# A change to a kernel

A Trainium2 kernel in raw Bass. Each change is traced through the code before it is run; then its result is given, and at the end why.

## The inputs

The reference program's inputs, by name, type and shape:

~~~text
L0_attn_hidden_states: float32 [2, 512, 512]
L0_attn_in_proj_w: float32 [18560, 512]
L0_attn_conv_w: float32 [10240, 1, 4]
L0_attn_conv_b: float32 [10240]
L0_attn_dt_bias: float32 [128]
L0_attn_A_log: float32 [128]
L0_attn_D: float32 [128]
L0_attn_norm_weight: float32 [8192]
L0_attn_out_proj_w: float32 [512, 8192]
L0_ffn_W: float32 [512, 512]
L0_ffn_b: float32 [512]
L0_ffn_A: float32 [64, 512]
L0_ffn_B: float32 [512, 64]
L0_ffn_gate_w: float32 [4, 512]
L0_ffn_gate_b: float32 [4]
~~~

## The kernel

This version passes the check below. Parts that the changes do not touch are left out, as marked.

~~~python
from contextlib import ExitStack
import numpy as np
import concourse.bass as bass
from concourse import mybir
F32 = mybir.dt.float32
F32R = mybir.dt.float32r
ALU = mybir.AluOpType
ACT = mybir.ActivationFunctionType
AXX = mybir.AxisListType.X
P = 128
NB, L, HID = 2, 512, 512
HEADS, HD, STATE, GROUPS, TAPS = 128, 64, 128, 8, 4
INTER = HEADS * HD
GN = GROUPS * STATE
KT = HID // P
NJ = L // P
NS = NJ - 1
STEPS = INTER // P
PER_GROUP = STEPS // GROUPS
EPS = 1e-5
RANKS = (8, 16, 32, 64)
MAXR = RANKS[-1]
NR = len(RANKS)
AG = MAXR + NR
UNITS = 2 * GROUPS + STEPS
# ... lines 26 to 47 left out
def mixer_kernel(nc, x, w_step, w_bc, w_dtag, w_out, par, headpar, w_ffn, w_b, b_ffn, b_gate, out):
    with ExitStack() as ctx:
# ... lines 50 to 55 left out
        ident = sb("ident", [P, P])
        causal = sb("causal", [P, P])
        ones = sb("ones", [P, 1])
# ... lines 59 to 69 left out
        ct = sb("ct", [P, GROUPS, L])
        btok = sb("btok", [P, GROUPS, NS, P])
# ... lines 72 to 83 left out
        ec_row = sb("ec_row", [P, 2, NS * P])
        mt = sb("mt", [P, 2, 2, L])
        cv = sb("cv", [P, 2, L])
        h2 = sb("h2", [P, 2, L])
        xt = sb("xt", [P, NJ, P])
        xd = sb("xd", [P, NS, P])
        S = sb("S", [P, NS, P])
        yo = sb("yo", [P, NS * P])
        tg = sb("tg", [P, L])
        sg = sb("sg", [P, 2, L])
        xg = sb("xg", [P, 2, L])
# ... lines 95 to 97 left out
        sqa = sb("sqa", [P, L])
        ms = sb("ms", [P, NJ])
# ... lines 100 to 122 left out
        seen = sb("seen", [P, NR, NJ])
        dab, dm, de = cs_row[:, 0, 0], cs_row[:, 0, 1], cs_row[:, 1, 0]
        dz, dw, dh, dden = sg[:, 0], sg[:, 1], tg[:, :], dab
        csT, dtT, ecT = xg[:, 0], xg[:, 1], tg[:, :]
        dec, dtd = yo[:, :], S[:, :, :].rearrange("p c k -> p (c k)")
        def bank(name):
# ... lines 129 to 135 stand in the diff
        ld_rawo = [sem(f"ld_rawo{i}") for i in range(2)]
        ld_cs = [sem(f"ld_cs{i}") for i in range(2)]
        ld_ec = [sem(f"ld_ec{i}") for i in range(2)]
        st_cs, st_out = sem("st_cs"), sem("st_out")
        pv, pa, pp, pe_ = sem("pro_dve"), sem("pro_act"), sem("pro_pool"), sem("pro_pe")
        a_ffn, p_ffn = sem("a_ffn"), sem("p_ffn")
        a_tap, a_th, a_tg, a_rl, a_ex, a_s1, a_xh, a_sq, a_wh, a_wn, a_woh, a_bt = (sem(n) for n in (
            "a_tap", "a_th", "a_tg", "a_rl", "a_ex", "a_s1", "a_xh", "a_sq", "a_wh", "a_wn", "a_woh", "a_bt"))
        p_wl, p_wol, p_xl, p_sqa, p_rr = (sem(n) for n in ("p_wl", "p_wol", "p_xl", "p_sqa", "p_rr"))
        v_tap, v_h2, v_x, v_xd, v_m, v_s, v_y1, v_off, v_add, v_xg, v_sg, v_g, v_ms, v_acc = (sem(n) for n in (
            "v_tap", "v_h2", "v_x", "v_xd", "v_m", "v_s", "v_y1", "v_off", "v_add", "v_xg", "v_sg", "v_g", "v_ms",
            "v_acc"))
        t_b, t_c, t_gm, t_bt, t_hs, t_g, t_t, t_st, t_d, t_off, t_out, t_ss = (sem(n) for n in (
            "t_b", "t_c", "t_gm", "t_bt", "t_hs", "t_g", "t_t", "t_st", "t_d", "t_off", "t_out", "t_ss"))
        def did(n, per=1, k=None):
            return n * per + (CR + (per if k is None else k))
        def landed(n):
            return 16 * (n // 2 + 1)
        def squares(b, m):
            return CR + (b * STEPS + m + 1) - (b * STEPS + m) // PER_GROUP - 1
# ... lines 156 to 158 left out
        def has(m):
            return 0 <= m < STEPS
# ... lines 161 to 164 left out
        def step(b, m):
            return b * LOADS + 1 + GROUPS + m
        def width(n):
            return KT * (P + AG) if n % LOADS == 0 else 2 * KT * P
        def chunk(c):
            return slice(P * c, P * (c + 1))
        block = ctx.enter_context(nc.Block())
        @block.sync
        def _(sp):
# ... lines 174 to 181 left out
            def load(n):
                r = n % LOADS
                src = w_dtag if r == 0 else w_bc[r - 1] if r <= GROUPS else w_step[r - 1 - GROUPS]
                sp.wait_ge(p_wl, did(n - 2))
                sp.dma_start(raw[:, n % 2, 0:width(n)], src).then_inc(ld_raw[n % 2], 16)
# ... lines 187 to 190 left out
            for b in range(NB):
                sp.wait_ge(t_d, did(b * STEPS - 1))
# ... lines 193 to 207 left out
                for m in range(-2, STEPS):
# ... lines 209 to 214 left out
                    if has(m + 1):
                        sp.wait_ge(a_ex, did(n - 1))
# ... lines 217 to 219 left out
                    if has(m):
                        sp.wait_ge(v_off, did(n - 2))
                        for h in range(2):
                            sp.dma_start(ec_row[HD * h:HD * (h + 1), m % 2, :],
                                         ec_dram[b, 2 * m + h:2 * m + h + 1, P:L].broadcast_to([HD, NS * P])) \
                                .then_inc(ld_ec[m % 2], 16)
            store(NB - 1)
            sp.wait_ge(st_out, NB * 16)
        @block.scalar
        def _(act):
            start(act, (a_tap, a_th, a_tg, a_rl, a_ex, a_s1, a_xh, a_sq, a_wh, a_wn, a_woh, a_bt))
            act.wait_ge(ld_const, 80)
            act.activation(nA[:, 0:1], hp[:, 1:2], ACT.Exp).then_inc(scaled, 1)
            def split_hi(n):
                act.wait_ge(ld_raw[n % 2], landed(n))
                act.activation(wh[:, n % 2, 0:width(n)], raw[:, n % 2, 0:width(n)], ACT.Copy).then_inc(a_wh, 1)
            def last_tap(un, u, src):
                act.wait_ge(v_h2, did(un - 2))
                act.activation(cv[:, u, :], src[:, :], ACT.Identity, bias=par_sb[:, un % UNITS, TAPS:TAPS + 1],
                               scale=par_sb[:, un % UNITS, TAPS - 1:TAPS]).then_inc(a_tap, 1)
            def tanh_conv(un, u, dst):
                act.wait_ge(v_tap, did(un, 3))
                act.activation(dst[:, :], cv[:, u, :], ACT.Tanh, scale=0.5).then_inc(a_th, 1)
            def rises(b, m, h):
                for j in range(NJ):
                    e = act.activation(mt[:, m % 2, h, chunk(j)], cs_row[:, m % 2, h, chunk(j)], ACT.Relu,
                                       bias=cs_tok[:, b, j, 2 * m + h:2 * m + h + 1], scale=-1.0)
                e.then_inc(a_rl, 1)
            def token_hi(b, j):
                act.wait_ge(pe_, b * PRO_PE + j + 1)
                act.activation(xTh[:, b, :, chunk(j)], bank_t[j % 2][:, :].rearrange("p (k t) -> p k t", k=KT),
                               ACT.Copy).then_inc(pa, 1)
            def split_ffn(b):
                act.wait_ge(ld_ffn, 16 * b + 16)
                act.wait_ge(t_g, did(b * STEPS - 1))
                act.activation(whf[b], raw_f, ACT.Copy).then_inc(a_ffn, 1)
            def take_b(b, g):
                act.wait_ge(t_bt, did(b * GROUPS + g))
                act.activation(btok[:, g], bo[3][:, 0:NS * P].rearrange("p (c k) -> p c k", c=NS),
                               ACT.Copy).then_inc(a_bt, 1)
            for b in range(NB):
# ... lines 261 to 268 left out
                act.activation(dab, bh[:, :], ACT.Abs, bias=hp[:, 0:1]).then_inc(pa, 1)
                act.wait_ge(pa, b * PRO_ACT + ACT_ABS)
                act.activation(de, dab, ACT.Exp, scale=-1.0).then_inc(pa, 1)
# ... lines 272 to 274 left out
                act.activation(ag[:, :, :].rearrange("p j c -> p (j c)"), bg[:, 0:NJ * AG], ACT.Copy).then_inc(pa, 1)
                split_hi(bc(b, 1))
                act.wait_ge(pv, b * PRO_DVE + PRO_DVE_SC)
                act.activation(ex[:, :, :], sc[:, :, :], ACT.Exp).then_inc(pa, 1)
                act.wait_ge(pv, b * PRO_DVE + PRO_DVE_CS)
                act.activation(ecT, csT, ACT.Exp).then_inc(pa, 1)
# ... lines 281 to 285 left out
                act.activation(uT, by[0:MAXR, :], ACT.Copy).then_inc(pa, 1)
                for g in range(GROUPS):
# ... lines 288 to 290 left out
                    last_tap(b * UNITS + 2 * g + 1, 1, bank_c[g % 2])
                    split_hi(bc(b, g + 2))
                    tanh_conv(b * UNITS + 2 * g, 0, bank_b[g % 2])
                    tanh_conv(b * UNITS + 2 * g + 1, 1, bank_c[g % 2])
                    if g >= 2:
                        take_b(b, g - 2)
                    if g == 4:
                        act.wait_ge(pe_, b * PRO_PE + PE_CS)
                        act.activation(cs_tok[:, b], bo[0][:, :].rearrange("p (j h) -> p j h", j=NJ), ACT.Copy)
                        act.activation(dt_tok[:, b], bo[1][:, :].rearrange("p (j h) -> p j h", j=NJ), ACT.Copy) \
                            .then_inc(pa, 1)
                    if g == 5:
                        act.wait_ge(pe_, b * PRO_PE + PE_TABD)
                        act.activation(dd_tok[:, b], bo[0][:, 0:NS * P].rearrange("p (j h) -> p j h", j=NS), ACT.Copy)
                        act.activation(cd_bc[:, b], bo[1][:, 0:(NS - 1) * P].rearrange("p (j h) -> p j h", j=NS - 1),
# ... lines 306 to 315 stand in the diff
                        else:
                            act.wait_ge(p_sqa, squares(b, m - 3))
                            act.activation(sq[:, :], xg[:, u, :], ACT.Square).then_inc(a_sq, 1)
                    if has(m):
# ... lines 320 to 358 stand in the diff
        @block.gpsimd
        def _(pool):
            start(pool, (p_wl, p_wol, p_xl, p_sqa, p_rr))
            pool.memset(ident[:, :], 0.0).then_inc(const_ok, 1)
            pool.memset(causal[:, :], 0.25).then_inc(const_ok, 1)
            pool.memset(ones[:, :], 1.0).then_inc(const_ok, 1)
# ... lines 365 to 367 left out
            pool.affine_select(out=ident[:, :], in_=ident[:, :], compare_op=ALU.not_equal, fill=1.0, base=0,
# ... lines 369 to 372 left out
            def scale_consts():
                pool.wait_ge(scaled, 1)
                pool.tensor_scalar(nA[:, 1:2], nA[:, 0:1], -1.0, 1.0, ALU.mult, ALU.mult).then_inc(scaled, 1)
# ... lines 376 to 379 left out
            def split_lo(n):
                pool.wait_ge(a_wh, did(n))
                for part in pieces(width(n)):
                    e = pool.tensor_tensor(wl[:, n % 2, part], raw[:, n % 2, part], wh[:, n % 2, part].bitcast(F32),
                                           ALU.subtract)
                e.then_inc(p_wl, 1)
            def rms(g):
                pool.wait_ge(v_ms, did(g))
                pool.tensor_tensor(rr[:, :], ms[:, :], minus_half[:, :], ALU.pow).then_inc(p_rr, 1)
# ... lines 389 to 391 left out
            for b in range(NB):
                if b == 0:
# ... lines 394 to 396 left out
                    split_lo(dtag(0))
# ... lines 398 to 401 left out
                if b == 0:
                    split_lo(bc(0, 0))
                pool.wait_ge(pv, b * PRO_DVE + PRO_DVE_XN)
                for j in range(NJ):
                    for part in pieces(HID):
                        e = pool.tensor_tensor(acc[:, b, j, part], acc[:, b, j, part], b_row[:, part], ALU.add)
                e.then_inc(pp, 1)
                for g in range(1, GROUPS):
# ... lines 410 to 418 stand in the diff
                                                   ALU.subtract)
                        e.then_inc(p_xl, 1)
                        if (m - 2) % PER_GROUP:
                            pool.wait_ge(a_sq, did(n - 2))
                            pool.wait_ge(p_sqa, squares(b, m - 3))
# ... lines 424 to 439 stand in the diff
            start(pe, (t_b, t_c, t_gm, t_bt, t_hs, t_g, t_t, t_st, t_d, t_off, t_out, t_ss))
            pe.wait_ge(const_ok, CONST)
            def three(dst, lhs, rhs, stop=True):
                pairs = [(lhs[a], rhs[c]) for a, c in ((0, 0), (0, 1), (1, 0))]
                for n, (a, c) in enumerate(pairs):
                    for k in range(KT):
                        mm = pe.matmul(dst, a(k), c(k), start=(n == 0 and k == 0),
                                       stop=(stop and n == 2 and k == KT - 1))
                return mm
            def weights(w, u, kind):
                return lambda k: w[:, u, (kind * KT + k) * P:(kind * KT + k + 1) * P]
            def tokens(t, b, j=None):
                return lambda k: t[:, b, k, :] if j is None else t[:, b, k, chunk(j)]
            def project(dst, b, u, kind):
                return three(dst[:, :], (weights(wh, u, kind), weights(wl, u, kind)), (tokens(xTh, b), tokens(xTl, b)))
            def turn_tokens(b, j):
                pe.wait_ge(pv, b * PRO_DVE + (PRO_DVE_VAR + j + 1 if j < 2 else PRO_DVE_XN + j - 1))
                for k in range(KT):
                    mm = pe.transpose(bank_t[j % 2][:, chunk(k)], xn[:, j, chunk(k)], ident[:, :])
                mm.then_inc(pe_, 1)
# ... lines 460 to 464 left out
            def project_ag(b):
                cols = lambda k: slice(KT * P + AG * k, KT * P + AG * (k + 1))
                for j in range(NJ):
                    mm = three(bg[:, AG * j:AG * (j + 1)], (tokens(xTh, b, j), tokens(xTl, b, j)),
                               tuple((lambda k, w=w: w[:, dtag(b) % 2, cols(k)]) for w in (wh, wl)))
                mm.then_inc(pe_, 1)
            def project_ffn(b):
                pe.wait_ge(p_ffn, b + 1)
                pe.wait_ge(v_acc, did(b * GROUPS - 1, NJ))
                for j in range(NJ):
                    mm = three(bo[j][:, :], (tokens(xTh, b, j), tokens(xTl, b, j)),
                               tuple((lambda k, w=w: w[:, HID * k:HID * (k + 1)]) for w in (whf[b], wlf[b])), stop=False)
                mm.then_inc(pe_, 1)
            def scores(b, g):
# ... lines 479 to 481 left out
                pe.wait_ge(v_h2, did(b * UNITS + 2 * g + 1))
                pe.wait_ge(v_g, did(n - 1))
                for j in range(NJ):
                    mm = pe.matmul(bo[2][:, chunk(j)], h2[:, u, chunk(j)], ct[:, g, chunk(j)], start=True, stop=True)
                mm.then_inc(t_gm, 1)
                pe.wait_ge(a_bt, did(n - 1))
                for c in range(NS):
                    mm = pe.transpose(bo[3][:, chunk(c)], h2[:, u, chunk(c)], ident[:, :])
                mm.then_inc(t_bt, 1)
            for b in range(NB):
                if b == 0:
                    for j in range(NJ):
                        turn_tokens(0, j)
                    project_dt(0)
                    project_ag(0)
                for g in range(GROUPS):
                    pe.wait_ge(p_wl, did(bc(b, g)))
                    if g == 0:
# ... lines 500 to 511 stand in the diff
                        pe.wait_ge(v_h2, did(b * UNITS + 2 * g - 3))
                    project(bank_c[g % 2], b, bc(b, g) % 2, 1).then_inc(t_c, 1)
                    if g == 0:
                        project_ffn(b)
                        pe.wait_ge(pv, b * PRO_DVE + PRO_DVE_UM)
                        for j in range(NJ):
                            mm = pe.transpose(by[0:MAXR, chunk(j)], um[:, j, :], ident[:, :])
                        mm.then_inc(pe_, 1)
                    if g == 1:
                        for j in range(NJ):
                            mm = pe.matmul(bo[j][:, :], uT[:, chunk(j)], w_b_sb[:, :], start=False, stop=True)
                        mm.then_inc(pe_, 1)
                    if g == 4:
                        for dst, src in ((bo[0], csT), (bo[1], dtT)):
                            for j in range(NJ):
                                mm = pe.transpose(dst[:, chunk(j)], src[:, chunk(j)], ident[:, :])
                        mm.then_inc(pe_, 1)
                    if g == 5:
                        pe.wait_ge(pa, b * PRO_ACT + ACT_TAB)
                        for c in range(NS):
                            pe.transpose(bo[0][:, chunk(c)], dtd[:, chunk(c)], ident[:, :])
                        for c in range(1, NS):
                            mm = pe.matmul(bo[1][:, chunk(c - 1)],
                                           ecT[:, P * c + P - 1:P * c + P].broadcast_to([P, P]),
                                           ident[:, :], start=True, stop=True)
                        mm.then_inc(pe_, 1)
                    if g >= 2:
# ... lines 539 to 592 stand in the diff
                        pe.wait_ge(p_wol, did(n - 2))
                        if m == 2:
                            pe.wait_ge(a_bt, did(b * GROUPS + (GROUPS - 1)))
                            pe.wait_ge(v_g, did(b * GROUPS + (GROUPS - 1)))
                        for j in range(NJ):
                            if first and m > 2:
                                pe.wait_ge(v_acc, did((n - 2) // PER_GROUP - 1, NJ, j + 1))
                            for k, (a, c) in enumerate(((xh, woh), (xh, wol), (xl, woh))):
# ... lines 601 to 618 stand in the diff
            def tap(un, u, src, k):
                if k == 1:
                    dve.wait_ge(a_tap, did(un))
                else:
                    dve.wait_ge(v_tap, did(un, 3, k - 1))
                dve.scalar_tensor_tensor(out=cv[:, u, k:], in0=src[:, 0:L - k],
                                         scalar=par_sb[:, un % UNITS, TAPS - 1 - k:TAPS - k], in1=cv[:, u, k:],
                                         op0=ALU.mult, op1=ALU.add).then_inc(v_tap, 1)
            def silu_conv(un, u, src, dst):
                dve.wait_ge(a_th, did(un))
                dve.scalar_tensor_tensor(out=dst, in0=src[:, :], scalar=1.0, in1=cv[:, u, :],
# ... lines 630 to 636 stand in the diff
                dve.wait_ge(t_out, did(g * PER_GROUP + (PER_GROUP - 1)))
# ... lines 638 to 649 stand in the diff
                done[b] += 1
                ins.then_inc(pv, 1)
            def link(b, ins):
                tick(b, ins)
                dve.wait_ge(pv, b * PRO_DVE + done[b])
            def norm_stats(b):
# ... lines 656 to 662 left out
                tick(b, dve.tensor_scalar(ve[:, :], mv[:, :, 1], EPS, None, ALU.add))
                assert done[b] == PRO_DVE_VAR
            def norm(b, j):
                dve.wait_ge(pp, b * PRO_POOL + POOL_RSTD)
                tick(b, dve.tensor_scalar(xn[:, j, :], acc[:, b, j, :], mv[:, j, 0:1], rstd[:, j:j + 1],
                                          ALU.subtract, ALU.mult))
            def token_lo(b, j):
                dve.wait_ge(pa, b * PRO_ACT + j + 1)
                tick(b, dve.tensor_tensor(xTl[:, b, :, chunk(j)],
                                          bank_t[j % 2][:, :].rearrange("p (k t) -> p k t", k=KT),
                                          xTh[:, b, :, chunk(j)].bitcast(F32), ALU.subtract))
            def soft_log(b):
                assert done[b] == PRO_DVE_XT
                dve.wait_ge(pa, b * PRO_ACT + ACT_DE)
                link(b, dve.tensor_scalar(dden, de, 2.0, None, ALU.add))
                link(b, dve.reciprocal(dden, dden))
                link(b, dve.tensor_tensor(dz, de, dden, ALU.mult))
                link(b, dve.tensor_tensor(dw, dz, dz, ALU.mult))
                if b > 0:
                    mean_square(b * GROUPS - 1)
                link(b, dve.tensor_scalar(dh, dw, SERIES[7], None, ALU.mult))
                for k in range(6, 0, -1):
                    link(b, dve.scalar_tensor_tensor(out=dh, in0=dh, scalar=SERIES[k], in1=dw, op0=ALU.add,
                                                     op1=ALU.mult))
                link(b, dve.scalar_tensor_tensor(out=dh, in0=dh, scalar=1.0, in1=dz, op0=ALU.add, op1=ALU.mult))
                assert done[b] == PRO_DVE_LOG
            def decays_and_route(b):
                over_r = lambda t: t.unsqueeze(2).broadcast_to([P, NJ, NR])
                dve.wait_ge(pa, b * PRO_ACT + ACT_AGC)
                link(b, dve.tensor_tensor(sc[:, :, :], ag[:, :, MAXR:AG],
                                          bg_row[:, :].unsqueeze(1).broadcast_to([P, NJ, NR]), ALU.add))
# ... lines 694 to 697 left out
                link(b, dve.scalar_tensor_tensor(out=dw, in0=dh, scalar=2.0, in1=dm, op0=ALU.mult, op1=ALU.add))
                link(b, dve.tensor_scalar(dh, dw, nA[:, 1:2], None, ALU.mult))
                dve.wait_ge(a_sq, did(b * STEPS - 1))
                dve.wait_ge(p_xl, did(b * STEPS - 1))
# ... lines 702 to 723 left out
                dve.wait_ge(t_off, did(b * STEPS - 1))
# ... lines 725 to 727 left out
            def mask_scores(b, g):
                dve.wait_ge(t_gm, did(b * GROUPS + g))
                dve.tensor_tensor(gt[:, g, :].rearrange("p (j c) -> p j c", j=NJ),
                                  bo[2][:, :].rearrange("p (j c) -> p j c", j=NJ),
                                  causal[:, :].unsqueeze(1).broadcast_to([P, NJ, P]), ALU.mult).then_inc(v_g, 1)
            for b in range(NB):
# ... lines 734 to 745 left out
                for g in range(GROUPS):
                    un = b * UNITS + 2 * g
                    for k in range(1, TAPS):
                        tap(un, 0, bank_b[g % 2], k)
                    for k in range(1, TAPS):
                        tap(un + 1, 1, bank_c[g % 2], k)
                    if g == 1:
                        dve.wait_ge(pe_, b * PRO_PE + PE_LORA)
                        dve.wait_ge(pp, b * PRO_POOL + POOL_ACC)
                        for j in range(NJ):
                            dve.tensor_tensor(acc[:, b, j, :], bo[j][:, :], acc[:, b, j, :], ALU.add).then_inc(pv, 1)
                    if g >= 2:
                        dve.wait_ge(t_bt, did(b * GROUPS + g - 2))
                    silu_conv(un, 0, bank_b[g % 2], h2[:, g % 2, :])
                    silu_conv(un + 1, 1, bank_c[g % 2], ct[:, g, :])
                    if g >= 2:
# ... lines 762 to 841 stand in the diff
_INS = ["x", "w_step", "w_bc", "w_dtag", "w_out", "par", "headpar", "w_ffn", "w_b", "b_ffn", "b_gate"]
def kernel(**inputs):
    import concourse.bacc as bacc
    from concourse.bass_utils import run_bass_kernel_spmd as run
    np_ = {k.split("_", 1)[1]: np.asarray(v) for k, v in inputs.items()}
    at = {k: np_[k] for k in np_}
    w = at["attn_in_proj_w"]
    ch = np.concatenate([np.arange(HD) + HD * h for h in _HEADS])
# ... lines 850 to 852 left out
    w_step = np.stack([by_d(w[INTER + ch]), by_d(w[ch])], axis=2)
    bch = np.concatenate([np.arange(STATE) + STATE * g for g in order])
    w_bc = np.stack([by_d(w[2 * INTER + bch]), by_d(w[2 * INTER + GN + bch])], axis=2)
    w_dt = by_d(w[2 * INTER + 2 * GN + np.array(_HEADS)])[0].reshape(P, -1)
# ... lines 857 to 882 left out
~~~

## The check

Each version is built for the chip and then run in the instruction-level simulator with its race detector on. The run must end, and the outputs must be finite and agree with the reference within bounds. A version can fail by a data race, a semaphore race, a deadlock, NaN or inf, wrong values, a read of memory that it has not written, or a refusal by the build. The simulator fills memory that was never written with NaN and refuses most reads of bytes that still belong to an earlier tile.

## Change 1, to the kernel above

~~~diff
--- before.py
+++ after.py
@@ -129,7 +129,7 @@
             return ctx.enter_context(nc.psum_tensor(name, [P, L], F32))
         bo = [bank(f"bo{j}") for j in range(NJ)]
         bh, bg, bt, by = bank("bh"), bank("bg"), bank("bt"), bank("by")
-        bank_b, bank_c, bank_t = (bh, bt), (bg, by), (bh, bg)
+        bank_b, bank_c, bank_t, bank_s = (bh, bt), (bg, by), (bh, bg), (bh, bt)
         ld_const, const_ok, scaled = sem("ld_const"), sem("const_ok"), sem("scaled")
         ld_x, ld_ffn = [sem(f"ld_x{i}") for i in range(NB)], sem("ld_ffn")
         ld_raw = [sem(f"ld_raw{i}") for i in range(2)]
@@ -306,10 +306,23 @@
                                        ACT.Copy).then_inc(pa, 1)
                 for m in range(-2, STEPS + 2):
                     n, un, u = b * STEPS + m, b * UNITS + 2 * GROUPS + m, m % 2
+                    mine, other = bank_s[u], bank_s[1 - u]
+                    if m == STEPS and b + 1 < NB:
+                        token_hi(b + 1, 0)
+                        token_hi(b + 1, 1)
                     if has(m - 2):
                         act.wait_ge(v_xg, did(n - 2))
                         act.wait_ge(t_out, did(n - 4))
                         act.activation(xh[:, u, :], xg[:, u, :], ACT.Copy).then_inc(a_xh, 1)
+                    if m == STEPS and b + 1 < NB:
+                        token_hi(b + 1, 2)
+                        token_hi(b + 1, 3)
+                    if has(m):
+                        act.wait_ge(t_hs, did(n))
+                        last_tap(un, u, mine)
+                        if m == 0:
+                            take_b(b, GROUPS - 2)
+                    if has(m - 2):
                         if (m - 2) % PER_GROUP == 0:
                             act.wait_ge(t_ss, did((n - 2) // PER_GROUP - 1))
                             act.activation(sqa[:, :], xg[:, u, :], ACT.Square).then_inc(a_sq, 1)
@@ -320,39 +333,26 @@
                         act.wait_ge(ld_cs[u], landed(n))
                         act.wait_ge(t_d, did(n - 2))
                         rises(b, m, 0)
-                        act.wait_ge(t_hs, did(n))
-                        last_tap(un, u, bh)
+                        act.wait_ge(t_g, did(n))
+                        act.wait_ge(v_sg, did(n - 1))
+                        act.activation(tg[:, :], bg[:, :], ACT.Tanh, scale=0.5).then_inc(a_tg, 1)
+                        tanh_conv(un, u, mine)
                         if m == 0:
-                            take_b(b, GROUPS - 2)
-                    if m == STEPS and b + 1 < NB:
-                        token_hi(b + 1, 0)
-                        token_hi(b + 1, 1)
-                    if has(m - 1):
-                        act.wait_ge(t_st, did(n - 1))
-                        act.wait_ge(t_off, did(n - 2))
-                        act.activation(S[:, 0, :], bt[:, 0:P], ACT.Copy).then_inc(a_s1, 1)
-                    if has(m):
-                        rises(b, m, 1)
-                        tanh_conv(un, u, bh)
-                        act.wait_ge(a_rl, did(n, 2))
-                        act.activation(mt[:, u], mt[:, u], ACT.Exp, scale=-1.0).then_inc(a_ex, 1)
-                    if m == STEPS and b + 1 < NB:
-                        token_hi(b + 1, 2)
-                        token_hi(b + 1, 3)
+                            take_b(b, GROUPS - 1)
                     if has(m - 1):
                         act.wait_ge(ld_rawo[1 - u], landed(n - 1))
                         act.activation(raw_o[:, 1 - u, :], raw_o[:, 1 - u, :], ACT.Identity,
                                        scale=par_sb[:, 2 * GROUPS + m - 1, 6:7]).then_inc(a_wn, 1)
-                    if has(m):
-                        act.wait_ge(t_g, did(n))
-                        act.wait_ge(v_sg, did(n - 1))
-                        act.activation(tg[:, :], bg[:, :], ACT.Tanh, scale=0.5).then_inc(a_tg, 1)
-                        if m == 0:
-                            take_b(b, GROUPS - 1)
-                    if has(m - 1):
                         act.wait_ge(a_wn, did(n - 1))
                         act.wait_ge(t_out, did(n - 3))
                         act.activation(woh[:, 1 - u, :], raw_o[:, 1 - u, :], ACT.Copy).then_inc(a_woh, 1)
+                        act.wait_ge(t_st, did(n - 1))
+                        act.wait_ge(t_off, did(n - 2))
+                        act.activation(S[:, 0, :], other[:, 0:P], ACT.Copy).then_inc(a_s1, 1)
+                    if has(m):
+                        rises(b, m, 1)
+                        act.wait_ge(a_rl, did(n, 2))
+                        act.activation(mt[:, u], mt[:, u], ACT.Exp, scale=-1.0).then_inc(a_ex, 1)
                     if has(m) and (has(m + 2) or b + 1 < NB):
                         act.wait_ge(t_g, did(n))
                         split_hi(step(b, m + 2))
@@ -410,9 +410,11 @@
                     split_lo(bc(b, g))
                 for m in range(-2, STEPS + 2):
                     n, u = b * STEPS + m, m % 2
-                    if m == STEPS - 3 and b + 1 < NB:
+                    if m == STEPS - 2 and b + 1 < NB:
                         inverse_dev(b + 1)
                     if has(m - 2):
+                        if m - 2 >= PER_GROUP and (m - 2) % PER_GROUP == 0:
+                            rms((n - 2) // PER_GROUP - 1)
                         pool.wait_ge(a_xh, did(n - 2))
                         for part in pieces(L):
                             e = pool.tensor_tensor(xl[:, u, part], xg[:, u, part], xh[:, u, part].bitcast(F32),
@@ -424,16 +426,16 @@
                             for part in pieces(L):
                                 e = pool.tensor_tensor(sqa[:, part], sqa[:, part], sq[:, part], ALU.add)
                             e.then_inc(p_sqa, 1)
+                    if has(m - 1) and 0 <= m - 1 and (m + 1 < STEPS or b + 1 < NB):
+                        split_lo(step(b, m + 1))
+                    elif m in (-1, 0):
+                        split_lo(step(b, m + 1))
                     if has(m - 1):
                         pool.wait_ge(a_woh, did(n - 1))
                         for part in pieces(HID):
                             e = pool.tensor_tensor(wol[:, 1 - u, part], raw_o[:, 1 - u, part],
                                                    woh[:, 1 - u, part].bitcast(F32), ALU.subtract)
                         e.then_inc(p_wol, 1)
-                    if m >= PER_GROUP and m < STEPS and (m - 2) % PER_GROUP == PER_GROUP - 1:
-                        rms((n - 2) // PER_GROUP)
-                    if m + 2 < STEPS or (m < STEPS and b + 1 < NB):
-                        split_lo(step(b, m + 2))
                 rms(b * GROUPS + (GROUPS - 1))
         @block.tensor
         def _(pe):
@@ -500,12 +502,12 @@
                         pe.wait_ge(pa, b * PRO_ACT + ACT_ABS)
                     elif g == 1:
                         pe.wait_ge(v_off, did(b * STEPS - 1))
-                        pe.wait_ge(v_ms, did(b * GROUPS - 1))
                     else:
                         pe.wait_ge(v_h2, did(b * UNITS + 2 * g - 4))
                     project(bank_b[g % 2], b, bc(b, g) % 2, 0).then_inc(t_b, 1)
                     if g == 0:
                         pe.wait_ge(pa, b * PRO_ACT + ACT_AGC)
+                        pe.wait_ge(v_ms, did(b * GROUPS - 1))
                     elif g == 1:
                         pe.wait_ge(pa, b * PRO_ACT + ACT_UT)
                     elif g >= 2:
@@ -539,54 +541,40 @@
                         scores(b, g - 2)
                 for m in range(STEPS + 2):
                     n, un, u = b * STEPS + m, b * UNITS + 2 * GROUPS + m, m % 2
+                    mine, other = bank_s[u], bank_s[1 - u]
+                    ends = has(m - 2) and (m - 2) % PER_GROUP == PER_GROUP - 1
+                    def sum_squares():
+                        pe.wait_ge(p_sqa, squares(b, m - 2))
+                        for j in range(NJ):
+                            mm = pe.matmul(bg[:, NS * P + j:NS * P + j + 1], sqa[:, chunk(j)], ones[:, 0:1],
+                                           start=True, stop=True)
+                        mm.then_inc(t_ss, 1)
                     if has(m):
                         pe.wait_ge(p_wl, did(step(b, m)))
-                        pe.wait_ge(v_h2, did(un - 1 if m else un - 4))
-                        project(bh, b, step(b, m) % 2, 0).then_inc(t_hs, 1)
+                        if m < 2:
+                            pe.wait_ge(v_h2, did(un - 4 + m))
+                        project(mine, b, step(b, m) % 2, 0).then_inc(t_hs, 1)
                         if m == 0:
                             scores(b, GROUPS - 2)
-                    if m == STEPS and b + 1 < NB:
-                        pe.wait_ge(v_h2, did(un - 1))
-                        turn_tokens(b + 1, 0)
-                        pe.wait_ge(v_sg, did(n - 1))
-                        turn_tokens(b + 1, 1)
-                    if has(m - 1):
-                        g = (m - 1) % GROUPS
-                        pe.wait_ge(v_xd, did(n - 1))
-                        pe.wait_ge(v_x, did(n - 1))
-                        if m == 1:
-                            pe.wait_ge(a_bt, did(b * GROUPS + (GROUPS - 1)))
-                        for c in range(NS):
-                            mm = pe.matmul(bt[:, chunk(c)], btok[:, g, c, :], xd[:, c, :], start=True, stop=True)
-                        mm.then_inc(t_st, 1)
-                        pe.wait_ge(v_m, did(n - 1))
-                        pe.wait_ge(v_xg, did(n - 2))
-                        for j in range(NJ):
-                            for h in range(2):
-                                mm = pe.matmul(by[HD * h:HD * (h + 1), chunk(j)], xt[:, j, HD * h:HD * (h + 1)],
-                                               mt[:, 1 - u, h, chunk(j)], start=True, stop=True)
-                        mm.then_inc(t_d, 1)
-                    if has(m):
-                        pe.wait_ge(v_sg, did(n - 1))
-                        if m == 0:
                             pe.wait_ge(v_h2, did(un - 3))
+                        else:
+                            pe.wait_ge(v_sg, did(n - 1))
+                        if has(m - 2):
+                            pe.wait_ge(v_off, did(n - 2))
+                        if m - 2 >= PER_GROUP and (m - 2) % PER_GROUP == 0:
+                            pe.wait_ge(v_ms, did((n - 2) // PER_GROUP - 1))
                         project(bg, b, step(b, m) % 2, 1).then_inc(t_g, 1)
                         if m == 0:
                             scores(b, GROUPS - 1)
-                    if m == STEPS and b + 1 < NB:
-                        turn_tokens(b + 1, 2)
-                        turn_tokens(b + 1, 3)
-                    if has(m - 1):
-                        pe.wait_ge(v_s, did(n - 1, 4))
-                        for c in range(NS):
-                            mm = pe.matmul(bt[:, chunk(c)], S[:, c, :], ct[:, g, chunk(c + 1)], start=True, stop=True)
-                        mm.then_inc(t_off, 1)
-                    if has(m - 2) and (m - 2) % PER_GROUP == PER_GROUP - 1:
-                        pe.wait_ge(p_sqa, squares(b, m - 2))
-                        for j in range(NJ):
-                            mm = pe.matmul(bt[:, NS * P + j:NS * P + j + 1], sqa[:, chunk(j)], ones[:, 0:1],
-                                           start=True, stop=True)
-                        mm.then_inc(t_ss, 1)
+                    elif b + 1 < NB:
+                        pe.wait_ge(v_off, did(n - 2))
+                        if m == STEPS:
+                            for j in range(NJ):
+                                turn_tokens(b + 1, j)
+                        else:
+                            project_ag(b + 1)
+                    if ends and m > STEPS:
+                        sum_squares()
                     if has(m - 2):
                         first = (m - 2) % PER_GROUP == 0
                         pe.wait_ge(p_xl, did(n - 2))
@@ -601,18 +589,41 @@
                                 mm = pe.matmul(bo[j][:, :], a[:, u, chunk(j)], c[:, u, :], start=(first and k == 0),
                                                stop=False, skip_group_check=True)
                         mm.then_inc(t_out, 1)
+                    if has(m - 1):
+                        g = (m - 1) % GROUPS
+                        pe.wait_ge(v_xd, did(n - 1))
+                        pe.wait_ge(v_x, did(n - 1))
+                        if m == 1:
+                            pe.wait_ge(a_bt, did(b * GROUPS + (GROUPS - 1)))
+                        for c in range(NS):
+                            mm = pe.matmul(other[:, chunk(c)], btok[:, g, c, :], xd[:, c, :], start=True, stop=True)
+                        mm.then_inc(t_st, 1)
+                        pe.wait_ge(v_m, did(n - 1))
+                        pe.wait_ge(v_xg, did(n - 2))
+                        for j in range(NJ):
+                            for h in range(2):
+                                mm = pe.matmul(by[HD * h:HD * (h + 1), chunk(j)], xt[:, j, HD * h:HD * (h + 1)],
+                                               mt[:, 1 - u, h, chunk(j)], start=True, stop=True)
+                        mm.then_inc(t_d, 1)
                     if m == STEPS and b + 1 < NB:
                         project_dt(b + 1)
                     if has(m):
                         pe.wait_ge(v_h2, did(un))
-                        pe.wait_ge(v_off, did(n - 1))
-                        if m >= PER_GROUP and (m - 2) % PER_GROUP == PER_GROUP - 1:
-                            pe.wait_ge(v_ms, did((n - 2) // PER_GROUP))
                         for j in range(NJ):
-                            mm = pe.transpose(bt[:, chunk(j)], h2[:, u, chunk(j)], ident[:, :])
+                            mm = pe.transpose(mine[:, chunk(j)], h2[:, u, chunk(j)], ident[:, :])
                         mm.then_inc(t_t, 1)
-                if b + 1 < NB:
-                    project_ag(b + 1)
+                    if has(m - 1):
+                        pe.wait_ge(v_sg, did(min(n, b * STEPS + STEPS - 1)))
+                        pe.wait_ge(v_off, did(n - 2))
+                        for c in range(NS):
+                            if c == 0:
+                                pe.wait_ge(a_s1, did(n - 1))
+                            else:
+                                pe.wait_ge(v_s, did(n - 1, 4, 2 * c))
+                            mm = pe.matmul(bg[:, chunk(c)], S[:, c, :], ct[:, g, chunk(c + 1)], start=True, stop=True)
+                        mm.then_inc(t_off, 1)
+                    if ends and m < STEPS:
+                        sum_squares()
         @block.vector
         def _(dve):
             start(dve, (v_tap, v_h2, v_x, v_xd, v_m, v_s, v_y1, v_off, v_add, v_xg, v_sg, v_g, v_ms, v_acc))
@@ -630,7 +641,7 @@
                                          op0=ALU.add, op1=ALU.mult).then_inc(v_h2, 1)
             def mean_square(g):
                 dve.wait_ge(t_ss, did(g))
-                dve.tensor_scalar(ms[:, :], bt[:, NS * P:NS * P + NJ], 1.0 / (INTER // GROUPS), 4 * EPS, ALU.mult, ALU.add) \
+                dve.tensor_scalar(ms[:, :], bg[:, NS * P:NS * P + NJ], 1.0 / (INTER // GROUPS), 4 * EPS, ALU.mult, ALU.add) \
                     .then_inc(v_ms, 1)
             def add_group(b, g):
                 dve.wait_ge(p_rr, did(g))
@@ -638,12 +649,12 @@
                 for j in range(NJ):
                     dve.scalar_tensor_tensor(out=acc[:, b, j, :], in0=bo[j][:, :], scalar=rr[:, j:j + 1],
                                              in1=acc[:, b, j, :], op0=ALU.mult, op1=ALU.add).then_inc(v_acc, 1)
-            def next_state(b, i, c):
+            def next_state(b, i, c, src):
                 for h in range(2):
                     cols = slice(HD * h, HD * (h + 1))
                     dve.scalar_tensor_tensor(out=S[:, c, cols], in0=S[:, c - 1, cols],
                                              scalar=cd_bc[:, b, c - 1, 2 * i + h:2 * i + h + 1],
-                                             in1=bt[:, P * c + HD * h:P * c + HD * (h + 1)],
+                                             in1=src[:, P * c + HD * h:P * c + HD * (h + 1)],
                                              op0=ALU.mult, op1=ALU.add).then_inc(v_s, 1)
             done = [0] * NB
             def tick(b, ins):
@@ -762,80 +773,79 @@
                         mask_scores(b, g - 2)
                 for m in range(STEPS + 2):
                     n, un, u = b * STEPS + m, b * UNITS + 2 * GROUPS + m, m % 2
+                    mine, other = bank_s[u], bank_s[1 - u]
                     ended = (n - 2) // PER_GROUP - 1 if m - 2 >= PER_GROUP and (m - 2) % PER_GROUP == 0 else None
                     heads = slice(2 * m - 2, 2 * m)
+                    if has(m - 2):
+                        dve.wait_ge(t_off, did(n - 2))
+                        dve.wait_ge(ld_ec[u], 2 * landed(n - 2))
+                        dve.tensor_tensor(yo[:, :], bg[:, 0:NS * P], ec_row[:, u, :], ALU.mult).then_inc(v_off, 1)
+                        if ended is not None:
+                            mean_square(ended)
+                        dve.wait_ge(v_off, did(n - 2))
+                        dve.wait_ge(v_y1, did(n - 2))
+                        dve.tensor_tensor(by[:, P:], by[:, P:], yo[:, :], ALU.add).then_inc(v_add, 1)
+                        dve.wait_ge(v_add, did(n - 2))
+                        dve.wait_ge(p_xl, did(n - 4))
+                        dve.wait_ge(a_sq, did(n - 4))
+                        dve.tensor_tensor(xg[:, u, :], by[:, :], sg[:, u, :], ALU.mult).then_inc(v_xg, 1)
+                    if m == STEPS and b + 1 < NB:
+                        token_lo(b + 1, 0)
+                        token_lo(b + 1, 1)
                     if has(m - 1):
                         dve.wait_ge(t_t, did(n - 1))
                         dve.wait_ge(t_st, did(n - 2))
                         if m == 1:
                             dve.wait_ge(pa, b * PRO_ACT + ACT_TABD)
                         dve.tensor_tensor(xd[:, :, :].rearrange("p j (h c) -> p j h c", h=2),
-                                          bt[:, 0:NS * P].rearrange("p (j h c) -> p j h c", j=NS, h=2),
+                                          other[:, 0:NS * P].rearrange("p (j h c) -> p j h c", j=NS, h=2),
                                           dd_tok[:, b, :, heads].unsqueeze(3).broadcast_to([P, NS, 2, HD]),
                                           ALU.mult).then_inc(v_xd, 1)
                         dve.wait_ge(t_d, did(n - 2))
                         dve.tensor_tensor(xt[:, :, :].rearrange("p j (h c) -> p j h c", h=2),
-                                          bt[:, :].rearrange("p (j h c) -> p j h c", j=NJ, h=2),
+                                          other[:, :].rearrange("p (j h c) -> p j h c", j=NJ, h=2),
                                           dt_tok[:, b, :, heads].unsqueeze(3).broadcast_to([P, NJ, 2, HD]),
                                           ALU.mult).then_inc(v_x, 1)
+                    if ended is not None:
+                        add_group(b, ended)
+                    if has(m - 1):
                         dve.wait_ge(a_ex, did(n - 1))
                         dve.wait_ge(v_g, did(b * GROUPS + min(m - 1, GROUPS - 1)))
                         dve.tensor_tensor(mt[:, 1 - u], mt[:, 1 - u],
                                           gt[:, (m - 1) % GROUPS, :].unsqueeze(1).broadcast_to([P, 2, L]),
                                           ALU.mult).then_inc(v_m, 1)
-                    if ended is not None:
-                        add_group(b, ended)
+                    if m == STEPS and b + 1 < NB:
+                        token_lo(b + 1, 2)
+                        token_lo(b + 1, 3)
                     if has(m):
-                        tap(un, u, bh, 1)
+                        for k in range(1, TAPS):
+                            tap(un, u, mine, k)
+                        if m == 0:
+                            dve.wait_ge(t_bt, did(b * GROUPS + GROUPS - 2))
+                            mask_scores(b, GROUPS - 2)
+                        dve.wait_ge(a_tg, did(n))
+                        dve.scalar_tensor_tensor(out=sg[:, u, :], in0=tg[:, :], scalar=1.0, in1=bg[:, :],
+                                                 op0=ALU.add, op1=ALU.mult).then_inc(v_sg, 1)
+                        dve.wait_ge(t_t, did(n - 2))
+                        if m == 1:
+                            dve.wait_ge(t_bt, did(b * GROUPS + GROUPS - 1))
+                        silu_conv(un, u, mine, h2[:, u, :])
+                        if m == 0:
+                            mask_scores(b, GROUPS - 1)
                     if has(m - 1):
-                        if m == STEPS and b + 1 < NB:
-                            token_lo(b + 1, 0)
-                            token_lo(b + 1, 1)
                         dve.wait_ge(a_s1, did(n - 1))
-                        next_state(b, m - 1, 1)
-                    if has(m):
-                        tap(un, u, bh, 2)
-                        tap(un, u, bh, 3)
-                    if has(m - 1):
+                        next_state(b, m - 1, 1, other)
                         dve.wait_ge(v_s, did(n - 1, 4, 2))
-                        next_state(b, m - 1, 2)
+                        next_state(b, m - 1, 2, other)
                         dve.wait_ge(t_d, did(n - 1))
                         dve.scalar_tensor_tensor(out=by[:, :], in0=h2[:, 1 - u, :],
                                                  scalar=par_sb[:, 2 * GROUPS + m - 1, 5:6], in1=by[:, :],
                                                  op0=ALU.mult, op1=ALU.add).then_inc(v_y1, 1)
-                    if m == STEPS and b + 1 < NB:
-                        token_lo(b + 1, 2)
-                        token_lo(b + 1, 3)
-                    if has(m):
-                        dve.wait_ge(t_t, did(n - 2))
-                        if m < 2:
-                            dve.wait_ge(t_bt, did(b * GROUPS + GROUPS - 2 + m))
-                        if m == 0:
-                            mask_scores(b, GROUPS - 2)
-                        silu_conv(un, u, bh, h2[:, u, :])
-                        dve.wait_ge(a_tg, did(n))
-                        dve.scalar_tensor_tensor(out=sg[:, u, :], in0=tg[:, :], scalar=1.0, in1=bg[:, :],
-                                                 op0=ALU.add, op1=ALU.mult).then_inc(v_sg, 1)
-                    if has(m - 1):
-                        if m >= PER_GROUP and (m - 2) % PER_GROUP == PER_GROUP - 1:
-                            mean_square((n - 2) // PER_GROUP)
-                        dve.wait_ge(t_off, did(n - 1))
-                        dve.wait_ge(ld_ec[1 - u], 2 * landed(n - 1))
-                        dve.tensor_tensor(yo[:, :], bt[:, 0:NS * P], ec_row[:, 1 - u, :], ALU.mult).then_inc(v_off, 1)
-                        dve.wait_ge(v_off, did(n - 1))
-                        dve.wait_ge(v_y1, did(n - 1))
-                        dve.tensor_tensor(by[:, P:], by[:, P:], yo[:, :], ALU.add).then_inc(v_add, 1)
-                        dve.wait_ge(v_add, did(n - 1))
-                        dve.wait_ge(p_xl, did(n - 3))
-                        dve.wait_ge(a_sq, did(n - 3))
-                        dve.tensor_tensor(xg[:, 1 - u, :], by[:, :], sg[:, 1 - u, :], ALU.mult).then_inc(v_xg, 1)
-                    if m == 0:
-                        mask_scores(b, GROUPS - 1)
-                    if b + 1 < NB and m == STEPS - 4:
+                    if b + 1 < NB and m == STEPS - 3:
                         norm_stats(b + 1)
-                    if b + 1 < NB and STEPS - 3 <= m < STEPS - 1:
+                    if b + 1 < NB and STEPS - 2 <= m < STEPS:
                         for j in range(2):
-                            norm(b + 1, 2 * (m - (STEPS - 3)) + j)
+                            norm(b + 1, 2 * (m - (STEPS - 2)) + j)
             mean_square(NB * GROUPS - 1)
             add_group(NB - 1, NB * GROUPS - 1)
 _HEADS = [h for i in range(STEPS) for h in (16 * (i // 8) + i % 8, 16 * (i // 8) + i % 8 + 8)]
~~~

### Trace

1. Hunks in order.
 - `bank_s = (bh, bt)`: hidden projections alternate between two banks.
 - ACT loop: `last_tap` and `tanh_conv` read `mine`; `S[:, 0, :]` comes from `other`; Square, gate tanh, `raw_o` and token turns are reordered.
 - Pool: `inverse_dev` at m=62, `rms` at the start of m=10, 18, ..., and `split_lo` at index m+1.
 - PE prologue: the `v_ms` wait moves from g=1 (`bt`) to g=0 (`bg`).
 - PE loop: `t_hs`, `t_st`, `t_t` use bh/bt; `t_g`, `t_off`, `t_ss` use `bg`; `project_ag` moves inside at m=65.
 - DVE: `mean_square` reads `bg`, `next_state` takes `src`, `yo` and `xg` move one trip later, and `norm_stats` and `norm` shift by one.

2. Bank `mine`. For m≥2, `project(mine...)` has no `v_h2` wait. Can it overwrite live data of m-2? PE at m-1 issued its off matmuls for m-2 behind `a_s1, did(n - 1)` and `v_s, did(n - 1, 4, 2 * c)`. At c=2 the offset is 4, so all four state updates are done. xd/xt reads closed before `t_st` through `v_xd` and `v_x`. For m=0, `did(un - 4)` is unit 12 (g=6, bh); for m=1, `un - 4 + 1` is unit 14 (g=7, bt). Closed.

3. Bank `bg`, gate side. At m, `project(bg...)` waits `v_sg, did(n - 1)` and `v_off, did(n - 2)`; m=0 waits unit 13 (g=6, bg). Off matmuls wait `v_sg` of n, which itself follows `a_tg`. The read of the previous off product is covered by `v_off`, and the sum columns by `v_ms` at m=10. Overwriting of live gate or off bytes is closed.

4. Pool counts. m=-1 and 0 split steps 0 and 1; m=1..64 split steps 2..65 when b=0, and stop at step 63 in the last batch. These are the same indices as before, without gap or repeat. The wl slot of step m+1 was last read by the projections of step m-1; `a_wh` for m+1 follows ACT's wait on `t_g` of m-1. Closed.

5. Deadlock, trip m=10. PE: hs(10), then bg(10) waits `v_off(8)` and `v_ms(0)`. DVE opens with yo(8) on `t_off(8)`, issued by PE at m=9, then `mean_square(0)` on `t_ss(0)`, also PE m=9. That waits `p_sqa` for 7, produced by Pool at m=9 from ACT's Square at m=9. Pool's `rms(0)` opens m=10. PE's out(8) waits `v_acc` from `add_group(0)`, which DVE reaches after xd/xt(9), needing `t_t(9)` and `t_st(8)` from PE m=9. No cycle.

6. Trip m=0 and 1. DVE's `mask_scores(6)` precedes sg; scores(7) waits `v_g` of 6. ACT's `take_b(6)` precedes the gate tanh, and `t_bt(6)` needs only `a_bt(5)`. silu at m=0 overwrites `h2[0]` after `t_bt(6)`; at m=1 it waits `t_bt(7)`. Closed.

7. Batch end, m=64. `turn_tokens` writes bh and bg. bh's states of 62 closed at m=63; bg waits `v_off(62)`, and `v_sg(63)` was taken at m=63. ACT turns 0 and 1, then xh(62), then 2 and 3; DVE's `token_lo` pairs match. Off(63) at c=0 waits only `a_s1(63)`, so could `token_lo(3)` still read bg? `project_dt(b + 1)` stands before it and consumes `xTl`; its wait is in left-out lines, so this point is not decided here. `norm` at m=62 and 63 comes before the turns.

8. Sum columns against `yo`. PE at m=9 (`ends`, since (9-2)%8=7) issues off(8) into `bg[:, chunk(c)]`, increments `t_off`, then runs `sum_squares()`, writing `bg[:, NS * P + j:...]`, columns 384..387. Its only wait is `p_sqa, squares(b, 7)`. DVE at m=10 runs `dve.wait_ge(t_off, did(n - 2))`, then reads `bg[:, 0:NS * P]` into `yo`; only afterwards does `mean_square(0)` wait `t_ss`. The bytes are disjoint, but the bank and all four quadrants are the same. Does anything order them?

9. Forward direction: DVE's waits before yo(8) are `t_off(8)`, `ld_ec`, and those of m=9 (`t_d(8)`, `a_s1(8)`, ...). None follows `t_ss(0)`, because `t_ss` is incremented after `t_off(8)` on PE. ACT's `t_ss` wait at m=10 feeds `a_sq(8)`, which yo(8) does not need. Reverse direction: `p_sqa` for 7 depends on xg(7), made by DVE at the start of m=9, hence on yo(7), not yo(8). The matmuls therefore do not wait for yo(8) either. The increment that releases the DVE read is immediately followed on PE by four writes to that bank.

10. The old order differs: `mean_square((n - 2) // PER_GROUP)` stood before the `t_off` wait and the `yo` read of `bt`, so `t_ss` separated PE's last bank write from the read. The Trainium skill's PSUM page says two engines on one bank and quadrant at once collide even at disjoint columns, and that guards go by bank, not address. The new order drops that guard. It recurs at m=18, 26, ..., 58.

11. The last group is different. At m=65 `sum_squares` waits `p_sqa` for 63, which needs xg(63), after yo(63), so that pair is ordered. With b=0, however, `project_ag(1)` precedes `sum_squares()` in the same bank, and ACT copies `bg[:, 0:NJ * AG]` (columns 0..271) into `ag`. The copy's own wait lies in left-out lines, so whether it follows `t_ss` is not shown. `mean_square` in `soft_log` reads the same bank too. This is a second, weaker exposure.

12. Other moved buffers. S: ACT waits `t_off(n - 2)`. `by`: `t_d(m-1)` waits `v_xg(m-2)`. `sqa`: the first Square waits `t_ss`. `ms`: `add_group` waits `p_rr` before a later `mean_square`. `xl`, `wol`: guarded through `a_xh` and `a_woh` on `t_out`. These close.

13. Weighing: values, counts and progress hold on the printed lines. The fault met first is at m=10 of batch 0, where PE writes bg columns 384..387 and DVE reads bg columns 0..383 with no order in either direction. It is a PSUM bank conflict if the detector works by bank, as the check's mention of such conflicts suggests; a detector working by bytes alone would let it pass. The forecast is a data race.

Verdict before the run: it fails with a data race (chance of passing: 36 in 100).

### Result

The version failed with a data race.

~~~text
PsumBankConflict: PSUM bank conflict (core 0): DVE READ(bg) and the earlier PE WRITE(bg) both use PSUM bank 5, partitions 0-31, and nothing orders them: the earlier instruction is PE instruction #899 and engine DVE is only synchronized with PE instructions through #895.
Prior Instruction I-9336 :  PE Matmult out=[dt.float32@bg_set+387:[[512, 128], [1, 1]]] in=[dt.float32@ones_set:[[1, 128], [1, 1]], dt.float32@sqa_set+384:[[512, 128], [1, 128]]] start_tensor_calc=True stop_tensor_calc=True tile_size=(128, 128) tile_position=(0, 0)  update:S[t_ss]++1
Current Instruction I-18755 : DVE TensorTensor wait:S[ld_ec0]>=160 out=[dt.float32@yo_set:[[384, 128], [1, 384]]] in=[dt.float32@bg_set:[[512, 128], [1, 384]], dt.float32@ec_row_set:[[768, 128], [1, 384]]] op=AluOpType.mult  update:S[v_off]++1
~~~

## Trying a fix

Steps 8 to 10 found it: `ld_ec0>=160` is 2 * landed(8), so the reader is yo(8); `bg_set+387` is the j=3 sum matmul, #899, four past #895, the `t_off` instruction. Step 11's `ag` copy likely repeats the slip, so its order needs mending too.

~~~diff
--- before.py
+++ after.py
@@ -573,6 +573,7 @@
                                 turn_tokens(b + 1, j)
                         else:
+                            sum_squares()
                             project_ag(b + 1)
-                    if ends and m > STEPS:
+                    elif ends:
                         sum_squares()
                     if has(m - 2):
@@ -690,6 +691,4 @@
                 link(b, dve.tensor_tensor(dz, de, dden, ALU.mult))
                 link(b, dve.tensor_tensor(dw, dz, dz, ALU.mult))
-                if b > 0:
-                    mean_square(b * GROUPS - 1)
                 link(b, dve.tensor_scalar(dh, dw, SERIES[7], None, ALU.mult))
                 for k in range(6, 0, -1):
@@ -701,4 +700,6 @@
                 over_r = lambda t: t.unsqueeze(2).broadcast_to([P, NJ, NR])
                 dve.wait_ge(pa, b * PRO_ACT + ACT_AGC)
+                if b > 0:
+                    mean_square(b * GROUPS - 1)
                 link(b, dve.tensor_tensor(sc[:, :, :], ag[:, :, MAXR:AG],
                                           bg_row[:, :].unsqueeze(1).broadcast_to([P, NJ, NR]), ALU.add))
@@ -778,9 +779,9 @@
                     heads = slice(2 * m - 2, 2 * m)
                     if has(m - 2):
+                        if ended is not None:
+                            mean_square(ended)
                         dve.wait_ge(t_off, did(n - 2))
                         dve.wait_ge(ld_ec[u], 2 * landed(n - 2))
                         dve.tensor_tensor(yo[:, :], bg[:, 0:NS * P], ec_row[:, u, :], ALU.mult).then_inc(v_off, 1)
-                        if ended is not None:
-                            mean_square(ended)
                         dve.wait_ge(v_off, did(n - 2))
                         dve.wait_ge(v_y1, did(n - 2))
~~~

`t_ss` now precedes every yo read that follows a sum, and PE's next `bg` projection still waits for both readers. At the batch end the sums precede `project_ag`, and `mean_square` follows the `ACT_AGC` wait, so the copy, the sums and their read are ordered. No count changes. The sums at m=65 need nothing from `project_ag`, so no cycle appears. The risk is a hidden fault in left-out prologue lines or a later bank conflict. Chance of passing: 80 in 100.

The patched version deadlocked.

~~~text
DeadlockException: Deadlock detected!
simulate(): machine quiescent with 47 timeline(s) still parked — deadlock:
  core 0 I-13284: parked on DeviceAcquire { device: Engine { engine: PE, component: WAIT_STAGE }, role: OTHER, parts: DeviceParts { mask: 65535, mode: 0 } }
  core 0 I-13284: parked on SemWait { wait: SyncWait { sync_type: semaphore, id: 151, ant_name: Some("v_ms"), wait_mode: sem_ge_imm, wait_value: Some(12), wait_reg: None }, receive_overhead_ns: 29 }
  core 0 I-13285: parked on DeviceAcquire { device: Engine { engine: PE, component: WAIT_STAGE }, role: OTHER, parts: DeviceParts { mask: 65535, mode: 0 } }
  core 0 I-13286: parked on DeviceAcquire { device: Engine { engine: PE, component: WAIT_STAGE }, role: OTHER, parts: DeviceParts { mask: 65535, mode: 0 } }
[cut]
~~~

### A second try, on top of the first

The bank conflict no longer shows; the first patch fell short by moving one call too far. The list is cut, but its first entry is a PE wait on `v_ms` >= 12. If CR is 4, likely, that is did(7): the wait `did(b * GROUPS - 1)` at g=0 of batch 1. It needs `mean_square(7)`, moved from `soft_log` into `decays_and_route`. Likely a left-out line between the two calls runs `add_group(0, 7)`: it waits `p_rr`, Pool's `rms(7)` waits `v_ms`, and DVE never reaches the moved call. PE, in order, stands past its own `ACT_AGC` wait, so the `ag` copy had completed without it. The repair can signal `v_ms` before `soft_log` returns, yet after the copy: the call goes to the end of `soft_log`, behind an `ACT_AGC` wait.

~~~diff
--- before.py
+++ after.py
@@ -696,10 +696,11 @@
                                                      op1=ALU.mult))
                 link(b, dve.scalar_tensor_tensor(out=dh, in0=dh, scalar=1.0, in1=dz, op0=ALU.add, op1=ALU.mult))
+                if b > 0:
+                    dve.wait_ge(pa, b * PRO_ACT + ACT_AGC)
+                    mean_square(b * GROUPS - 1)
                 assert done[b] == PRO_DVE_LOG
             def decays_and_route(b):
                 over_r = lambda t: t.unsqueeze(2).broadcast_to([P, NJ, NR])
                 dve.wait_ge(pa, b * PRO_ACT + ACT_AGC)
-                if b > 0:
-                    mean_square(b * GROUPS - 1)
                 link(b, dve.tensor_tensor(sc[:, :, :], ag[:, :, MAXR:AG],
                                           bg_row[:, :].unsqueeze(1).broadcast_to([P, NJ, NR]), ALU.add))
~~~

With `mean_square(7)` back inside `soft_log`, Pool's `rms(7)` and any `add_group` after the call can proceed. All ticks of `soft_log` come before the new wait, so a copy that needed one of them would still run; the sums already precede `project_ag`. `mean_square` ticks no `pv`, so the counts stand. The remaining risk is a fault later in batch 1 that the deadlock hid, or a left-out line that orders the calls otherwise. Chance of passing: 84 in 100.

The patched version passed the check.

The patched version passed the check; it was not run on a chip. The two runs bear out the reordered `yo` read, and the second try's return of `mean_square` to `soft_log` removes the deadlock. That `CR` is 4 and that a left-out line runs `add_group` between the calls stay guesses, though they fit. The first forecast's "no cycle appears" proved false.

The patch cures the fault. It gives up the overlap of that read with the sums, and `project_ag(1)` now waits for the last sums. No run tested the batch-end hunks alone, so step 11's exposure is not proven.

## Why change 1 failed

Accesses by two engines to one PSUM bank and quadrant must be ordered: the detector applies that rule, as does the Trainium skill's PSUM page. Before the change the `t_ss` wait inside `mean_square` stood ahead of the `yo` read and protected it; the change put that wait after the read.

A run on a chip could go wrong too: that page gives a `PSUM_COLLISION` error and wrong data for colliding reads. No run showed whether the two overlap in time on a chip.

For the deadlock, a signal must stand ahead of any wait in its own queue that depends on it.

The trace in hindsight. Steps 8 to 10 decided it; they named the pair, the trip m=10 and the lost `t_ss` guard.

Step 1 is false in saying that `tanh_conv` reads `mine`: it reads `cv` and writes its result into `mine`. Step 6 is false in "`t_bt(6)` needs only `a_bt(5)`": PE's `scores` also waits `v_h2` of unit 13 and `v_g` of 5 first. Step 7 is false in "Off(63) at c=0 waits only `a_s1(63)`": `v_sg` of 63 and `v_off` of 62 are waited just before. None of these touches the finding.

Step 13 is false in "the check's mention of such conflicts": the printed check names a data race and no PSUM bank conflict. The result settles that step's doubt: the detector goes by bank. Steps 7 and 11 rested partly on left-out waits. No run showed step 11's exposure as a fault; the patched version puts the sums before `project_ag` and `mean_square` after the `ACT_AGC` wait.

To carry over. Where two engines access one PSUM bank in the same quadrant, check that waits order the two accesses, even when their columns are disjoint, and recheck this when a read that carries such a wait moves after another read of that bank. When a read is moved to restore that order, check that no wait it now stands behind needs the signal it gives.
